# A change to a kernel

A Trainium2 kernel in raw Bass. Each change is traced through the code before it is run; then its result is given, and at the end why.

## The inputs

From the reference program:

~~~python
kernel_name = 'mk_seq_postln_d1_jaxref_r8_28d2cb'
_drawn_inputs = setup_inputs
def setup_inputs(seed: int=0):
    np.random.seed(seed)
    _w = jnp.asarray
    def _L0_attn_setup():
        import jax, jax.numpy as jnp
        import numpy as np
        NUM_HEADS = 16
        D_MODEL = 128
        D_K = D_MODEL // NUM_HEADS
        MAX_SEQ_LEN = 512
        ROPE_BASE = 10000.0
        BATCH = 2
        SEQ_LEN = 256
        def _rope_tables(seq_len, d_k, base=ROPE_BASE):
            theta = 1.0 / base ** (jnp.arange(0, d_k, 2, dtype=jnp.float32) / d_k)
            m = jnp.arange(seq_len, dtype=jnp.float32)
            m_theta = jnp.outer(m, theta)
            ang = jnp.concatenate([m_theta, m_theta], axis=-1)
            return (jnp.cos(ang), jnp.sin(ang))
        def _apply_rope(x, cos, sin):
            d2 = x.shape[-1] // 2
            x1, x2 = (x[..., :d2], x[..., d2:])
            x_flip = jnp.concatenate([-x2, x1], axis=-1)
            return x * cos + x_flip * sin
        key = jax.random.key(seed)
        kx, kq, kk, kv, ko = jax.random.split(key, 5)
        s = 1.0 / np.sqrt(D_MODEL)
        x = jax.random.normal(kx, (BATCH, SEQ_LEN, D_MODEL), dtype=jnp.float32)
        W_Q = jax.random.uniform(kq, (D_MODEL, D_MODEL), jnp.float32, -s, s)
        W_K = jax.random.uniform(kk, (D_MODEL, D_MODEL), jnp.float32, -s, s)
        W_V = jax.random.uniform(kv, (D_MODEL, D_MODEL), jnp.float32, -s, s)
        W_O = jax.random.uniform(ko, (D_MODEL, D_MODEL), jnp.float32, -s, s)
        return {'x': x, 'W_Q': W_Q, 'W_K': W_K, 'W_V': W_V, 'W_O': W_O}
    _L0_attn_in = _L0_attn_setup()
    def _L0_ffn_setup():
        import jax, jax.numpy as jnp
        import numpy as np
        B, S, F, E, K = (4, 128, 128, 8, 2)
        H = 4 * F
        key = jax.random.key(seed)
        ks = jax.random.split(key, 7)
        def xavier(k, shape):
            fan_in, fan_out = (shape[-2], shape[-1])
            scale = jnp.sqrt(6.0 / (fan_in + fan_out))
            return jax.random.uniform(k, shape, jnp.float32, -scale, scale)
        return {'x': jax.random.normal(ks[0], (B, S, F), jnp.float32), 'Wg': xavier(ks[1], (F, E)), 'bg': jnp.zeros((E,), jnp.float32), 'W1': xavier(ks[2], (E, F, H)), 'b1': jnp.zeros((E, H), jnp.float32), 'W2': xavier(ks[3], (E, H, F)), 'b2': jnp.zeros((E, F), jnp.float32)}
    _L0_ffn_in = _L0_ffn_setup()
    _d = {'L0_attn_x': _L0_attn_in['x'], 'L0_attn_W_Q': _L0_attn_in['W_Q'], 'L0_attn_W_K': _L0_attn_in['W_K'], 'L0_attn_W_V': _L0_attn_in['W_V'], 'L0_attn_W_O': _L0_attn_in['W_O'], 'L0_ffn_Wg': _L0_ffn_in['Wg'], 'L0_ffn_bg': _L0_ffn_in['bg'], 'L0_ffn_W1': _L0_ffn_in['W1'], 'L0_ffn_b1': _L0_ffn_in['b1'], 'L0_ffn_W2': _L0_ffn_in['W2'], 'L0_ffn_b2': _L0_ffn_in['b2']}
    _x0 = _d['L0_attn_x']
    _d['L0_attn_x'] = jax.random.normal(jax.random.fold_in(jax.random.key(seed), 1), (4, 1024, 128), dtype=_x0.dtype)
    del _x0
    return _d
def setup_inputs(seed=0):
    import zlib
    import numpy as np
    out = dict(_drawn_inputs(seed))
    spreads = {'L0_ffn_bg': (0.0, 0.1), 'L0_ffn_b1': (0.0, 0.1), 'L0_ffn_b2': (0.0, 0.1)}
    factors = {}
    for name, (base, spread) in spreads.items():
        noise = np.random.default_rng([zlib.crc32(name.encode()), seed]).standard_normal(out[name].shape)
        drawn = base * np.exp(spread * noise) if base else spread * noise
        out[name] = jnp.asarray(drawn.astype(out[name].dtype))
    for name, factor in factors.items():
        out[name] = (out[name] * factor).astype(out[name].dtype)
    return out
~~~

## The kernel

This version passes the check below. Parts that the changes do not touch are left out, as marked.

~~~python
from contextlib import ExitStack
import numpy as np
import concourse.bass as bass
from concourse import mybir
F32 = mybir.dt.float32
BF16 = mybir.dt.bfloat16
ALU = mybir.AluOpType
ACT = mybir.ActivationFunctionType
AX = mybir.AxisListType
P = 128
B, S, D = 4, 1024, 128
H, DK = 16, 8
E, HID = 8, 512
NT = B * S // P
BT = S // P
GH = 4
NG = H // GH
CH = 512
# ... lines 19 to 24 left out
SCALE = float(np.float32(1.0) / np.sqrt(np.float32(DK)))
EPS = 1e-5
GATE_EPS = 1e-8
TL = 8
# ... lines 29 to 34 stand in the diff
def pass_a_items():
    items = []
    for sb in range(BT):
        whole, rest = divmod((sb + 1) * P, CH)
# ... lines 39 to 53 left out
A_ITEMS = pass_a_items()
B_STEPS = pass_b_steps()
NA, NB = len(A_ITEMS), len(B_STEPS)
NU = B * NG
# ... lines 58 to 67 left out
def schedule():
    quota = a_quota()
    ev = []
# ... lines 71 to 77 left out
    def after(bt):
        order = [
            [("T1", bt, 0)], [("T1", bt, 1)], [("WO", bt, 0)], [("WO", bt, 1)],
            [("LNM", bt, 0)], [("LNM", bt, 1)], [("LNV", bt, 0)], [("LNR", bt, 0)], [("LNR", bt, 1)],
            [("LNA", bt, 0)], [("LNA", bt, 1)], [("T2", bt, 0)], [("T2", bt, 1), ("XC", bt)], [("LG", bt)],
            [("RA", bt, 0)], [("RX", bt), ("RS", bt, 0)], [("RB", bt, 0)], [("RB", bt, 1)],
            [("RC", bt, 0)], [("RC", bt, 1)], [("RK", bt)], [("RD", bt, 0)], [("RD", bt, 1)],
            [("RE", bt, 0)], [("RE", bt, 1)], [("RF", bt, 0)], [("RF", bt, 1)],
        ] + [[("SC", bt, i), ("SC", bt, i + 1)] for i in range(0, 2 * BT, 2)] + ([[], [("SW", bt)]] if bt < B - 1 else [])
        plan = {3 + i: events for i, events in enumerate(order)}
        return plan
    for u in range(NU):
        for k in range(NB):
# ... lines 91 to 116 left out
            if k == 2 and u + 2 < NU:
                ev.append(("LOAD", u + 2))
            if k == 5 and u + 1 < NU:
                ev.append(("VX", u + 1))
            if k == A_END + 1 and u + 1 < NU:
# ... lines 122 to 131 stand in the diff
            out.append((e, r))
            r += 1
        else:
            out.append((e, None))
    return out, r
EVENTS, RING_TOTAL = schedule()
# ... lines 138 to 144 stand in the diff
          "LNV": 1, "LNR": 1, "RS": 1, "XC": 1, "RA": 1, "RX": 1, "RB": 1, "RC": 1, "RK": 1, "RD": 1, "RE": 1, "RF": 1, "SC": 1, "SW": 1}
assert RING_BATCH % RING == 0
for turn in range(1, TURNS):
    moved = [((e[0], e[1] + turn * STRIDE[e[0]]) + e[2:], r if r is None else r + turn * RING_BATCH) for e, r in BODY]
# ... lines 149 to 162 left out
def build(nc, xT, x, w, wg, bg, w1, b1, w2, b2,
          cs, ident, halves, maskA, before, tile128, tokens, tiles, first_row, out):
    ctx = ExitStack()
    with ctx:
        def sb(name, shape, dt=F32):
            return ctx.enter_context(nc.sbuf_tensor(name, shape, dt))
        def sem(name):
            return ctx.enter_context(nc.semaphore(name))
        stack = nc.dram_tensor("stack", [2, B, ROWS // 8, H, 8, S], BF16, kind="Internal").ap()
        pairs = nc.dram_tensor("pairs", [(E * CAPT + SPARE) * P, ROW], F32, kind="Internal").ap()
        results = nc.dram_tensor("results", [2 * B * S, D], F32, kind="Internal").ap()
        xT_sb = sb("xT_sb", [P, B * S])
        x_sb = sb("x_sb", [P, NT, D])
# ... lines 176 to 183 left out
        id_sb = sb("id_sb", [P, P])
# ... lines 185 to 192 left out
        region = sb("region", [P, 16384])
        logits = sb("logits", [P, BT, E])
        rt = xT_sb[:, 0:9 * BT * E].rearrange("p (k t e) -> p k t e", k=9, t=BT)
        xr = xT_sb[:, 9 * BT * E:9 * BT * E + 2 * BT * ROW].rearrange("p (t k n) -> p t k n", t=BT, k=2)
        r1 = sb("r1", [P, 8, BT])
        iota_e = sb("iota_e", [P, E])
        before_sb = sb("before_sb", [P, 2, P])
# ... lines 200 to 205 stand in the diff
        cnt = sb("cnt", [P, 2, E, BT])
        small = sb("small", [P, 6, E])
        ends = sb("ends", [P, NTILE, E])
        expert_f = sb("expert_f", [P, 2, NTILE])
        expert = sb("expert", [P, NTILE], mybir.dt.int32)
        tile_at = sb("tile_at", [P, NTILE], mybir.dt.int32)
        slot_f = sb("slot_f", [P, 2, BT])
        slot = sb("slot", [P, 2, BT], mybir.dt.uint32)
        pad_row = sb("pad_row", [P, E], mybir.dt.int32)
# ... lines 215 to 238 left out
        xg = region[:, 13568:13568 + TL * ROW].rearrange("p (b n) -> p b n", b=TL)
        xgT = region[:, 0:256].rearrange("p (b n) -> p b n", b=2)
        hb = region[:, 256:1280].rearrange("p (b n) -> p b n", b=2)
        hg = region[:, 1280:2304].rearrange("p (b n) -> p b n", b=2)
# ... lines 243 to 250 stand in the diff
        rstd = sb("rstd", [P, BT])
        stats_all = sb("stats_all", [P, NT, 6])
        mean_all = sb("mean_all", [P, NT])
        dev_all = sb("dev_all", [P, 3, NT])
        rstd_all = sb("rstd_all", [P, NT])
        shift_all = sb("shift_all", [P, NT])
        banks = ctx.enter_context(nc.psum_tensor("banks", [P, 8, CH], F32))
# ... lines 258 to 263 stand in the diff
        x_in = sem("x_in")
        late_in = sem("late_in")
        fill_set = sem("fill_set")
# ... lines 267 to 282 left out
        ring_read = sem("ring_read")
# ... lines 284 to 288 left out
        pv_done = sem("pv_done")
# ... lines 290 to 304 left out
        route = sem("route")
        spare_in = sem("spare_in")
        pad_ready = sem("pad_ready")
        tiles_ready = sem("tiles_ready")
        slots_ready = sem("slots_ready")
        pairs_out = sem("pairs_out")
        pair_in = [sem(f"pair_in{k}") for k in range(TL)]
        xg_turned = sem("xg_turned")
        xgT_ready = sem("xgT_ready")
# ... lines 314 to 318 left out
        y_read = sem("y_read")
        ys_ready = sem("ys_ready")
        result_out = [sem(f"result_out{k}") for k in range(TL)]
        back_in = [sem(f"back_in{k}") for k in range(B)]
        first_added = sem("first_added")
        scales_ready = sem("scales_ready")
        last_ready = sem("last_ready")
# ... lines 326 to 330 left out
        def _(sp):
# ... lines 332 to 386 left out
            def visit(e, r, at):
# ... lines 388 to 400 left out
                elif e[0] == "MROWS":
                    v = e[1]
                    sp.wait_ge(ring_read, at(RING_OF[("MT", v)] + 1, RING_BATCH))
# ... lines 404 to 406 left out
                    if v == 0:
                        for i in range(2):
                            for part in range(3):
                                sp.wait_ge(stored[i][part], 16 * 2 * (NCH // 2))
                        sp.dma_start(x_sb[:, :, :], x.rearrange("(t p) n -> p t n", p=P)).then_inc(x_in, 16)
                    elif v == 1:
                        sp.wait_ge(iota_done, 3)
# ... lines 414 to 443 stand in the diff
                else:
                    sp.wait_ge(last_ready, 1)
                sp.dma_start(out.rearrange("(b t p) n -> b p t n", b=B, p=P)[b], x_sb[:, b * BT:(b + 1) * BT, :]
                             ).then_inc(out_done, 16)
            sp.wait_ge(out_done, 16 * B)
        @block.tensor
        def _(pe):
            mm = nc.tensor.matmul
# ... lines 452 to 471 left out
            def visit(e, r, at):
# ... lines 473 to 557 left out
                elif kind in ("T1", "WO", "T2"):
                    bt, c = e[1:]
                    if kind == "T1":
                        pe.wait_ge(ring_read, at(RING_OF[("OT", 2 * NG * bt + 2 * NG - 1)] + 1, RING_BATCH))
                    elif kind == "WO":
                        pe.wait_ge(ring_read, at(RING_OF[("T1", bt, c)] + 1, RING_BATCH))
                    else:
                        pe.wait_ge(x1_done, at(2 * bt + c + 1, 2))
                    for t in range(4):
                        cols = slice(t * P, (t + 1) * P)
                        if kind == "T1":
                            last = nc.tensor.transpose(ring[:, bank, cols], attn[:, 4 * c + t, :], id_sb[:, :])
                        elif kind == "WO":
                            last = mm(ring[:, bank, cols], aT[:, c, cols], w_sb[:, 5, :], start=(t == 0), stop=True,
                                      skip_group_check=True)
                        else:
# ... lines 574 to 589 stand in the diff
            def stage_up(turn, k):
                pe.wait_ge(w1e_ready, turn * TL + (k + 1))
                pe.wait_ge(xgT_ready, turn * TL + (k + 1))
# ... lines 593 to 607 stand in the diff
                if c < NCH:
                    i = c % 2
                    act.wait_ge(rotated, c + 1)
                    if c >= 2:
                        act.wait_ge(stored[i][0], 16 * 2 * (c // 2))
                    nc.scalar.copy(parts[:, i, 0, :, :], rem[:, i, 0, :, :]).then_inc(part_done, 1)
                if c == NCH:
                    for k in range(NT // 4):
                        act.wait_ge(v_done, k + 1)
                        nc.scalar.copy(v_sb[:, 4 * k:4 * k + 4, :],
                                       banks[:, k, :].rearrange("p (t n) -> p t n", t=4)).then_inc(v_read, 1)
# ... lines 619 to 624 left out
            def visit(e, r, at):
# ... lines 626 to 633 left out
                elif e[0] == "EV":
# ... lines 635 to 638 left out
                    nc.scalar.copy(ot[:, n % 2, :], pv[:, :]).then_inc(ot_ready, 1)
                elif e[0] == "XC":
                    bt = e[1]
                    act.wait_ge(x1_done, at(2 * bt + 2, 2))
                    nc.scalar.copy(xr[:, :, 1, 0:D], xr[:, :, 0, 0:D]).then_inc(x1_copied, 1)
                    nc.scalar.copy(x_sb[:, bass.ds(at(bt * BT, BT), BT), :], xr[:, :, 0, 0:D]).then_inc(x1_copied, 1)
                elif e[0] == "RX":
                    act.wait_ge(top_in, at(e[1] + 1, 1))
                    nc.scalar.activation(rt[:, 1, :, :], rt[:, 0, :, :], ACT.Exp).then_inc(top_exp, 1)
            walk(act, visit)
            def stage_tx(turn, k):
# ... lines 650 to 662 stand in the diff
                nc.scalar.copy(w1e[:, k % 2, :], w1_sb[:, bass.ds(e, 1), :].rearrange("p a n -> p (a n)")
# ... lines 664 to 673 stand in the diff
                    ins.then_inc(fin_ready, 1)
        @block.vector
        def _(ve):
            v = nc.vector
            link = [0]
            def chain(ins):
                link[0] += 1
                ins.then_inc(dve, 1)
                ve.wait_ge(dve, link[0])
            v.memset(region[:, 0:8192], 0.0).then_inc(stacks_clear, 1)
# ... lines 684 to 735 left out
            def softmax(chain):
                chain(v.tensor_reduce(r1[:, 1, :], rt[:, 1, :, :], AX.X, ALU.add))
                chain(v.reciprocal(r1[:, 2, :], r1[:, 1, :]))
                chain(v.tensor_tensor(rt[:, 2, :, :], rt[:, 1, :, :], bc(r1[:, 2, :]), ALU.mult))
            def choose(r, half, chain):
                src, top = rt[:, 2 + r, :, :], r1[:, 3 + 3 * r, :]
                if half == 0:
                    if r == 0:
                        ve.wait_ge(iota_done, E + 3)
                    chain(v.tensor_reduce(top, src, AX.X, ALU.max))
                    chain(v.tensor_tensor(rt[:, 4, :, :], src, bc(top), ALU.is_equal))
                    chain(v.tensor_tensor(rt[:, 5, :, :], rt[:, 4, :, :], ib, ALU.mult))
                else:
                    chain(v.tensor_reduce(r1[:, 4, :], rt[:, 5, :, :], AX.X, ALU.min))
                    chain(v.tensor_tensor(rt[:, 6 + r, :, :], ib, bc(r1[:, 4, :]), ALU.is_equal))
                    if r == 0:
                        chain(v.scalar_tensor_tensor(rt[:, 3, :, :], rt[:, 6, :, :], -2.0, rt[:, 2, :, :],
                                                     ALU.mult, ALU.add))
                    else:
                        v.tensor_tensor(rt[:, 4, :, :], rt[:, 6, :, :], rt[:, 7, :, :], ALU.add).then_inc(top_mask, 1)
            def weigh(bt, half, chain, at):
                if half == 0:
                    chain(v.tensor_tensor(r1[:, 5, :], r1[:, 3, :], r1[:, 6, :], ALU.add))
                    chain(v.tensor_scalar(r1[:, 5, :], r1[:, 5, :], GATE_EPS, None, ALU.add))
                    chain(v.reciprocal(r1[:, 7, :], r1[:, 5, :]))
                    chain(v.tensor_tensor(xr[:, :, 0, D], r1[:, 3, :], r1[:, 7, :], ALU.mult))
                    chain(v.tensor_tensor(xr[:, :, 1, D], r1[:, 6, :], r1[:, 7, :], ALU.mult))
                else:
                    for w in range(2):
                        chain(v.tensor_copy(xr[:, :, w, D + 1], tokens_sb[:, w, bass.ds(at(bt * BT, BT), BT)]))
            def running_sums(half, chain):
                if half == 0:
                    chain(v.tensor_copy(cnt[:, 0, :, :], ranks[:, 1, :, :].rearrange("p t e -> p e t")))
                for i, sh in enumerate((1, 2, 4)):
                    if (i > 0) == half:
                        src, dst = cnt[:, i % 2, :, :], cnt[:, 1 - i % 2, :, :]
                        chain(v.tensor_copy(dst[:, :, 0:sh], src[:, :, 0:sh]))
                        chain(v.tensor_tensor(dst[:, :, sh:BT], src[:, :, sh:BT], src[:, :, 0:BT - sh], ALU.add))
            def place(half, chain):
                row = rt[:, 5, :, :]
                if half == 0:
                    chain(v.tensor_tensor(row, cnt[:, 1, :, :].rearrange("p e t -> p t e"), ranks[:, 1, :, :],
                                          ALU.subtract))
                    chain(v.tensor_tensor(row, row, ranks[:, 0, :, :], ALU.add))
                    chain(v.tensor_tensor(row, row, next_row[:, :].unsqueeze(1).broadcast_to([P, BT, E]), ALU.add))
                    chain(v.tensor_tensor(next_row[:, :], next_row[:, :], cnt[:, 1, :, BT - 1], ALU.add))
                else:
                    for w in range(2):
# ... lines 784 to 789 stand in the diff
            def visit(e, r, at):
                kind = e[0]
                if r is not None:
                    bank = r % RING
                    ve.wait_ge(ring_full, at(r + 1, RING_BATCH))
                def read(ins):
                    ins.then_inc(ring_read, 1)
                if kind == "A":
# ... lines 798 to 800 left out
                    dst = mx[:, unit % 2, hs, sb_] if t0 == 0 else mx2[:, unit % 2, hs, sb_ - BT // 2]
                    src = ring[:, bank, 0:len(slots) * n].rearrange("p (k n) -> p k n", k=len(slots))
# ... lines 803 to 829 left out
                elif kind in ROUTE_STEPS:
                    bt, half = e[1:]
                    order = list(ROUTE_STEPS)
# ... lines 833 to 861 stand in the diff
                    ve.wait_ge(x_in, 16)
                    read(v.tensor_tensor(y1[:, c, :, :], ring[:, bank, :].rearrange("p (t n) -> p t n", t=4),
                                         x_sb[:, bass.ds(at(bt * BT + 4 * c, BT), 4), :], ALU.add))
                elif kind in ("LNM", "LNV", "LNR"):
                    bt, half = e[1:]
                    done = [bt * PER_LN + {"LNM": half * BT // 2, "LNV": BT, "LNR": BT + 7 + half * 5}[kind]]
                    def step(ins):
                        ins.then_inc(ln, 1)
                        done[0] += 1
                    sync = lambda: ve.wait_ge(ln, at(done[0], PER_LN))
# ... lines 872 to 879 left out
                    else:
                        sync()
                        if half == 0:
                            root_start(rstd[:, :], dev[:, 1, :], step, sync)
                        for _ in range(1 + half):
# ... lines 885 to 890 stand in the diff
                        ve.wait_ge(xr_free, at(bt + 1, 1))
                    for t in range(4):
                        k = 4 * c + t
                        last = v.tensor_scalar(xr[:, k, 0, 0:D], y1[:, c, t, :], mean[:, k:k + 1],
# ... lines 895 to 968 stand in the diff
            pp.memset(fill[:, 0, :], 0.0).then_inc(fill_set, 1)
            pp.memset(fill[:, 1, :], 1.0).then_inc(fill_set, 1)
            pp.memset(pad[:, :], 0.0).then_inc(iota_done, 1)
            pool.wait_ge(iota_done, 1)
            pp.memset(pad[:, D:D + 1], 0.0).then_inc(iota_done, 1)
            pp.memset(pad[:, D + 1:D + 2], NOWHERE).then_inc(iota_done, 1)
            for e in range(E):
                pp.memset(iota_e[:, e:e + 1], float(e - E)).then_inc(iota_done, 1)
            pp.memset(vx[:, :, :, :, :], 0.0).then_inc(vx_set, 1)
# ... lines 978 to 996 left out
            def visit(e, r, at):
# ... lines 998 to 1006 left out
                elif e[0] == "SPLIT":
# ... lines 1008 to 1017 left out
                    pp.tensor_tensor(part[1], rest, none, ALU.add).then_inc(msplit, 1)
                    pool.wait_ge(msplit, at(unit * 4 + 3, 4 * NG))
                    pp.tensor_tensor(part[2], rest, part[1], ALU.subtract).then_inc(msplit, 1)
                elif e[0] == "SC":
                    bt, i = e[1:]
                    if i == 0:
                        pool.wait_ge(x1_copied, at(2 * bt + 2, 2))
                        pool.wait_ge(slots_ready, at(bt + 1, 1))
                        pool.sem_inc(mask_turns, 1)
                    t, w_ = divmod(i, 2)
# ... lines 1028 to 1033 stand in the diff
                    pool.sem_inc(mask_turns, 1)
                    block_ = probs[i % 6][:, :, 0:P]
                    pp.affine_select(out=block_, in_=block_, compare_op=ALU.is_ge, fill=0.0, base=0,
                                     pattern=[[0, 2], [1, P]], channel_multiplier=-1).then_inc(masked, 1)
            walk(pool, visit)
            bound = pool.to_reg(2 * B * S - 1)
            def stage_out(turn, k):
                pool.wait_ge(ys_ready, turn * TL + (k + 1))
                pool.sem_inc(turns_out, 1)
# ... lines 1043 to 1056 stand in the diff
        for stage, n in stages:
            if 0 <= t + n:
                stage(0, t + n)
# ... lines 1060 to 1073 stand in the diff
    from concourse.bass_utils import run_bass_kernel_spmd
    f = lambda a: np.asarray(a)
    x = f(L0_attn_x).reshape(B * S, D)
    flip = np.arange(D).reshape(H, 2, DK // 2)[:, ::-1].reshape(-1)
# ... lines 1078 to 1110 left out
~~~

## The check

Each version is built for the chip and then run in the instruction-level simulator with its race detector on. The run must end, and the outputs must be finite and agree with the reference within bounds. A version can fail by a data race, a semaphore race, a deadlock, NaN or inf, wrong values, a read of memory that it has not written, or a refusal by the build. The simulator fills memory that was never written with NaN and refuses most reads of bytes that still belong to an earlier tile.

## Change 1, to the kernel above

~~~diff
--- before.py
+++ after.py
@@ -29,6 +29,9 @@
 NTILE = -(-(2 * B * S // P + E - 1) // TL) * TL
 CAPT = B * S // P + 1
 SPARE = NTILE - 2 * B * S // P
+EARLY = (2 * (B - 1) * BT - (E - 1)) // TL * TL
+LATE = NTILE - EARLY
+OLD = -(-(2 * (B - 1) * BT + E - 1) // TL) * TL
 ROW = D + 4
 NOWHERE = float(1 << 20)
 RING = 3
@@ -122,10 +125,13 @@
                 ev += [("MT", u + 1), ("MROWS", u + 1)]
             if u >= NG:
                 ev += after(u // NG - 1).get(u % NG * NB + k, [])
+            if u == NU - 1 and k == NB - 2:
+                ev.append(("TA",))
     last = NU * NB - 1
     ev += [("PV", last), ("EV", 2 * NU - 1), ("OT", 2 * NU - 1)]
-    for _, events in sorted(after(B - 1).items()):
-        ev += events
+    ev.append(("END",))
+    for i, (_, events) in enumerate(sorted(after(B - 1).items())):
+        ev += [("TILE", i)] + events
     r, out = 0, []
     for e in ev:
         if e[0] in ("A", "MT", "OT", "T1", "WO", "T2", "LG", "RK"):
@@ -138,7 +144,34 @@
 RING_OF = {e: r for e, r in EVENTS if r is not None}
 MARKS = [i for i, (e, r) in enumerate(EVENTS) if e[0] == "MARK"]
 TURNS = B - 2
-PROLOGUE, BODY, EPILOGUE = EVENTS[:MARKS[0]], EVENTS[MARKS[0]:MARKS[1]], EVENTS[MARKS[TURNS]:]
+END = EVENTS.index((("END",), None))
+PROLOGUE, BODY, EPILOGUE = EVENTS[:MARKS[0]], EVENTS[MARKS[0]:MARKS[1]], EVENTS[MARKS[TURNS]:END]
+def tile_events():
+    groups = []
+    for e, r in EVENTS[END + 1:]:
+        if e[0] == "TILE":
+            groups.append([])
+        else:
+            groups[-1].append((e, r))
+    chain = [g for g in groups if g[0][0][0] != "SC"]
+    plan = {}
+    for i, g in enumerate(chain):
+        plan.setdefault(2 * i // 3, []).extend(g)
+    first = 2 * (len(chain) - 1) // 3 + 1
+    scatters = [e for g in groups if g[0][0][0] == "SC" for e in g]
+    for i, e in enumerate(scatters):
+        plan.setdefault(first + i // 2, []).append(e)
+    for i in range(4):
+        plan.setdefault(first + i, []).append((("TB", i), None))
+    done = max(plan)
+    assert done < EARLY - TL + 2
+    at = OLD + 6
+    for b in range(B - 1):
+        plan.setdefault(at + 3 * b, []).append((("ADD", b), None))
+        plan.setdefault(at + 3 * b + 1, []).append((("SUM", b, 0), None))
+        plan.setdefault(at + 3 * b + 2, []).append((("SUM", b, 1), None))
+    return plan
+TILE_EVENTS = tile_events()
 RING_BATCH = sum(r is not None for _, r in BODY)
 STRIDE = {"A": NG, "SPLIT": NG, "MT": NG, "MROWS": NG, "LOAD": NG, "VX": NG, "MARK": NG, "QK": 2 * NB * NG,
           "PV": NB * NG, "EV": 2 * NG, "OT": 2 * NG, "T1": 1, "WO": 1, "LNM": 1, "LNA": 1, "T2": 1, "LG": 1,
@@ -200,6 +233,9 @@
         tile128_sb = sb("tile128_sb", [P, NT])
         tokens_sb = sb("tokens_sb", [P, 2, NT])
         tiles_sb = sb("tiles_sb", [P, NTILE])
+        done_e = sb("done_e", [P, 4, E])
+        group_n = sb("group_n", [P, 6, 2 * E])
+        group_at = sb("group_at", [P, 2 * E + 1])
         first_row_sb = sb("first_row_sb", [P, E])
         next_row = sb("next_row", [P, E])
         ranks = sb("ranks", [P, 2, BT, E])
@@ -243,8 +279,8 @@
         w1e = region[:, 2304:3328].rearrange("p (b n) -> p b n", b=2)
         yb = region[:, 3328:3584].rearrange("p (b n) -> p b n", b=2)
         ys = region[:, 3584:4608].rearrange("p (b n) -> p b n", b=TL)
-        back = [a[:, i * 2 * BT * D:(i + 1) * 2 * BT * D].rearrange("p (k t n) -> p k t n", k=2, n=D)
-                for a in (xT_sb[:, :], region[:, 0:4096]) for i in range(2)]
+        back = [region[:, 4608 + i * 2 * BT * D:4608 + (i + 1) * 2 * BT * D].rearrange("p (k t n) -> p k t n", k=2, n=D)
+                for i in range(B)]
         stats = sb("stats", [P, BT, 6])
         mean = sb("mean", [P, BT])
         dev = sb("dev", [P, 3, BT])
@@ -258,6 +294,9 @@
         ring = banks[:, 0:RING, :]
         score = banks[:, RING:RING + 4, :].rearrange("p (k w) n -> p k w n", k=2)
         pv = banks[:, RING + 4, :]
+        turned = [banks[:, RING, 0:P], banks[:, RING + 4, 0:P]]
+        hidden = [banks[:, RING + 1 + i, :] for i in range(2)]
+        down = [banks[:, RING + 3, 2 * P * i:2 * P * i + D] for i in range(2)]
         weights_in = sem("weights_in")
         xT_in = [sem(f"xT_in{b}") for b in range(B)]
         loads = sem("loads")
@@ -414,30 +453,45 @@
                         sp.dma_start(pairs[E * CAPT * P:, :].rearrange("(t p) n -> p t n", p=P),
                                      pad[:, :].unsqueeze(1).broadcast_to([P, SPARE, ROW])).then_inc(spare_in, 16)
             walk(sp, visit)
+            def load_pairs(turn, k):
+                t = sp.value_load(tile_at[0:1, bass.ds(turn * TL + k, 1)], min_val=0, max_val=E * CAPT + SPARE - 1)
+                if not (isinstance(turn, int) and turn == 0):
+                    sp.wait_ge(ys_ready, turn * TL + (k + 1 - TL))
+                sp.dma_start(xg[:, k, :], pairs.rearrange("(t p) n -> t p n", p=P)[bass.ds(t, 1)]
+                             .rearrange("o p n -> p (o n)")).then_inc(pair_in[k], 16)
+            def load_back(b):
+                for k in range(2):
+                    sp.dma_start(back[b][:, k, :, :], results[k * B * S + b * S:k * B * S + (b + 1) * S, :]
+                                 .rearrange("(t p) n -> p t n", p=P)).then_inc(back_in[b], 16)
+            sp.wait_ge(tiles_ready, 1)
+            sp.wait_ge(pv_done, NB * (NU - 1))
+            for k in range(TL):
+                load_pairs(0, k)
+            with sp.Fori(1, EARLY // TL - 1) as turn:
+                for k in range(TL):
+                    load_pairs(turn, k)
             sp.wait_ge(pad_ready, 1)
             for e_ in range(E):
                 row = sp.value_load(pad_row[0:1, e_:e_ + 1], min_val=0, max_val=(E * CAPT - 1) * P)
                 sp.dma_start(pairs[bass.ds(row, P), :], pad[:, :]).then_inc(spare_in, 16)
-            sp.wait_ge(tiles_ready, 1)
+            for k in range(TL):
+                load_pairs(EARLY // TL - 1, k)
+            sp.wait_ge(tiles_ready, 2)
             sp.wait_ge(spare_in, 16 * (1 + E))
             sp.wait_ge(pairs_out, 16 * 2 * NT)
-            def load_pairs(turn, k):
-                t = sp.value_load(tile_at[0:1, bass.ds(turn * TL + k, 1)], min_val=0, max_val=E * CAPT + SPARE - 1)
-                if not isinstance(turn, int):
-                    sp.wait_ge(ys_ready, turn * TL + (k + 1 - TL))
-                sp.dma_start(xg[:, k, :], pairs.rearrange("(t p) n -> t p n", p=P)[bass.ds(t, 1)]
-                             .rearrange("o p n -> p (o n)")).then_inc(pair_in[k], 16)
-            for k in range(TL):
-                load_pairs(0, k)
-            with sp.Fori(1, NTILE // TL) as turn:
+            with sp.Fori(EARLY // TL, NTILE // TL - 1) as turn:
                 for k in range(TL):
                     load_pairs(turn, k)
             for k in range(TL):
+                load_pairs(NTILE // TL - 1, k)
+                if k == 1:
+                    for i in range(TL):
+                        sp.wait_ge(result_out[i], 16 * (OLD // TL))
+                if k in (1, 3, 5):
+                    load_back(k // 2)
+            for k in range(TL):
                 sp.wait_ge(result_out[k], 16 * (NTILE // TL))
-            for b in range(B):
-                for k in range(2):
-                    sp.dma_start(back[b][:, k, :, :], results[k * B * S + b * S:k * B * S + (b + 1) * S, :]
-                                 .rearrange("(t p) n -> p t n", p=P)).then_inc(back_in[b], 16)
+            load_back(B - 1)
             for b in range(B):
                 if b < B - 1:
                     sp.wait_ge(fin_ready, b + 1)
@@ -574,16 +628,17 @@
                             last = nc.tensor.transpose(ring[:, bank, cols], xr[:, 4 * c + t, 0, 0:D], id_sb[:, :])
                     last.then_inc(ring_full, 1)
             walk(pe, visit)
-            pe.wait_ge(ring_read, RING_TOTAL)
             pe.wait_ge(tiles_ready, 1)
             pe.wait_ge(late_in, 32)
             def stage_down(turn, k):
+                if first_late(turn, k):
+                    pe.wait_ge(tiles_ready, 2)
                 e = pe.value_load(expert[0:1, bass.ds(turn * TL + k, 1)], min_val=0, max_val=E - 1)
                 pe.wait_ge(gelu_done, turn * TL + (k + 1))
                 if not first_use(turn, k):
                     pe.wait_ge(y_read, turn * TL + (k - 1))
                 for hc in range(HC):
-                    last = mm(banks[:, 6 + k % 2, 0:D], hg[:, k % 2, hc * P:(hc + 1) * P],
+                    last = mm(down[k % 2], hg[:, k % 2, hc * P:(hc + 1) * P],
                               w2_sb[:, bass.ds(e, 1), hc, :].rearrange("p a n -> p (a n)"),
                               start=(hc == 0), stop=(hc == HC - 1))
                 last.then_inc(y_done, 1)
@@ -593,15 +648,15 @@
                 if not first_use(turn, k):
                     pe.wait_ge(hb_ready, turn * TL + (k - 1))
                 for hc in range(HC):
-                    last = mm(banks[:, 2 + k % 2, hc * P:(hc + 1) * P], w1e[:, k % 2, hc * P:(hc + 1) * P],
+                    last = mm(hidden[k % 2][:, hc * P:(hc + 1) * P], w1e[:, k % 2, hc * P:(hc + 1) * P],
                               xgT[:, k % 2, :], start=(hc == 0), stop=(hc == HC - 1), skip_group_check=True)
                 last.then_inc(h_done, 1)
             def stage_tx(turn, k):
                 pe.wait_ge(pair_in[k], turn * 16 + 16)
                 if not first_use(turn, k):
                     pe.wait_ge(xgT_ready, turn * TL + (k - 1))
-                nc.tensor.transpose(banks[:, k % 2, 0:P], xg[:, k, 0:D], id_sb[:, :]).then_inc(xg_turned, 1)
-            pipeline(pe, ((stage_down, 0), (stage_up, 2), (stage_tx, 3)))
+                nc.tensor.transpose(turned[k % 2], xg[:, k, 0:D], id_sb[:, :]).then_inc(xg_turned, 1)
+            pipeline(pe, ((stage_down, 0), (stage_up, 2), (stage_tx, 3)), visit)
         @block.scalar
         def _(act):
             for c in range(NCH + 1):
@@ -650,13 +705,15 @@
                 act.wait_ge(xg_turned, turn * TL + (k + 1))
                 if not first_use(turn, k):
                     act.wait_ge(h_done, turn * TL + (k - 1))
-                nc.scalar.copy(xgT[:, k % 2, :], banks[:, k % 2, 0:P]).then_inc(xgT_ready, 1)
+                nc.scalar.copy(xgT[:, k % 2, :], turned[k % 2]).then_inc(xgT_ready, 1)
             def stage_gelu(turn, k):
                 act.wait_ge(hb_ready, turn * TL + (k + 1))
                 if not first_use(turn, k):
                     act.wait_ge(y_done, turn * TL + (k - 1))
                 nc.scalar.activation(hg[:, k % 2, :], hb[:, k % 2, :], ACT.Gelu_apprx_tanh).then_inc(gelu_done, 1)
             def stage_w1(turn, k):
+                if first_late(turn, k):
+                    act.wait_ge(tiles_ready, 2)
                 e = act.value_load(expert[0:1, bass.ds(turn * TL + k, 1)], min_val=0, max_val=E - 1)
                 if not first_use(turn, k):
                     act.wait_ge(h_done, turn * TL + (k - 1))
@@ -664,10 +721,10 @@
                                ).then_inc(w1e_ready, 1)
             act.wait_ge(tiles_ready, 1)
             act.wait_ge(late_in, 32)
-            pipeline(act, ((stage_tx, 2), (stage_gelu, 1), (stage_w1, 3)))
+            pipeline(act, ((stage_tx, 2), (stage_gelu, 1), (stage_w1, 3)), visit)
             for t in range(NT - BT):
-                if t % (2 * BT) == 0:
-                    act.wait_ge(scales_ready, t // (2 * BT) + 1)
+                if t == 0:
+                    act.wait_ge(scales_ready, 1)
                 ins = nc.scalar.activation(x_sb[:, t, :], x_sb[:, t, :], ACT.Identity, bias=shift_all[:, t:t + 1],
                                            scale=rstd_all[:, t:t + 1])
                 if t % BT == BT - 1:
@@ -784,6 +841,74 @@
                         chain(v.tensor_tensor(rt[:, 8, :, :], rt[:, 6 + w, :, :], row, ALU.mult))
                         chain(v.tensor_reduce(slot_f[:, w, :], rt[:, 8, :, :], AX.X, ALU.add))
                     v.tensor_copy(slot[:, :, :], slot_f[:, :, :]).then_inc(slots_ready, 1)
+            over_e = lambda a, n: a.unsqueeze(2).broadcast_to([P, E, n])
+            over_t = lambda a, n: a.unsqueeze(1).broadcast_to([P, n, a.shape[1]])
+            n_e, ceil_e, rest_e, skip_e = (done_e[:, i, :] for i in range(4))
+            more = ends[:, 0:NT, :].rearrange("p t e -> p e t")
+            def prefix(buf, n):
+                for i, sh in enumerate(1 << j for j in range(n.bit_length() - 1)):
+                    src, dst = buf[:, i, :], buf[:, i + 1, :]
+                    chain(v.tensor_copy(dst[:, 0:sh], src[:, 0:sh]))
+                    chain(v.tensor_tensor(dst[:, sh:n], src[:, sh:n], src[:, 0:n - sh], ALU.add))
+            def early_tiles():
+                ve.wait_ge(route, 2 + (B - 1) * PER_ROUTE)
+                chain(v.tensor_tensor(n_e, next_row[:, :], first_row_sb[:, :], ALU.subtract))
+                chain(v.tensor_tensor(more, over_e(n_e, NT), tile128_sb[:, :].unsqueeze(1).broadcast_to([P, E, NT]),
+                                      ALU.is_gt))
+                chain(v.tensor_reduce(ceil_e, more, AX.X, ALU.add))
+                chain(v.tensor_scalar(n_e, n_e, 1.0 - P, None, ALU.add))
+                chain(v.tensor_tensor(more, over_e(n_e, NT), tile128_sb[:, :].unsqueeze(1).broadcast_to([P, E, NT]),
+                                      ALU.is_gt))
+                chain(v.tensor_reduce(small[:, 0, :], more, AX.X, ALU.add))
+                prefix(small, E)
+                chain(v.tensor_scalar(small[:, 4, :], small[:, 0, :], -1.0, float(CAPT), ALU.mult, ALU.add))
+                early = ends[:, 0:EARLY, :]
+                chain(v.tensor_tensor(early, tiles_sb[:, 0:EARLY].unsqueeze(2).broadcast_to([P, EARLY, E]),
+                                      over_t(small[:, 3, :], EARLY), ALU.is_ge))
+                chain(v.tensor_reduce(expert_f[:, 0, 0:EARLY], early, AX.X, ALU.add))
+                chain(v.tensor_scalar(expert[:, 0:EARLY], expert_f[:, 0, 0:EARLY], float(E - 1), None, ALU.min))
+                chain(v.tensor_tensor(early, early, over_t(small[:, 4, :], EARLY), ALU.mult))
+                chain(v.tensor_reduce(expert_f[:, 1, 0:EARLY], early, AX.X, ALU.add))
+                v.tensor_tensor(tile_at[:, 0:EARLY], expert_f[:, 1, 0:EARLY], tiles_sb[:, 0:EARLY], ALU.add
+                                ).then_inc(tiles_ready, 1)
+                chain(v.tensor_tensor(rest_e, small[:, 0, :], small[:, 3, :], ALU.subtract))
+                chain(v.tensor_scalar(rest_e, rest_e, float(EARLY), 0.0, ALU.add, ALU.max))
+                chain(v.tensor_tensor(skip_e, rest_e, small[:, 0, :], ALU.min))
+                chain(v.tensor_tensor(group_n[:, 0, 0:E], ceil_e, skip_e, ALU.subtract))
+                chain(v.tensor_scalar(small[:, 5, :], first_row_sb[:, :], 1.0 / P, None, ALU.mult))
+                chain(v.tensor_tensor(group_at[:, 0:E], small[:, 5, :], skip_e, ALU.add))
+                chain(v.tensor_tensor(group_at[:, E:2 * E], small[:, 5, :], ceil_e, ALU.add))
+                chain(v.tensor_scalar(group_at[:, 2 * E:2 * E + 1], small[:, 5, E - 1:E], float(CAPT), None, ALU.add))
+                chain(v.tensor_tensor(group_n[:, 5, :], group_at[:, 1:2 * E + 1], group_at[:, 0:2 * E], ALU.subtract))
+            def late_tiles(part):
+                late = ends[:, :, :].rearrange("p t e -> p (t e)")[:, 0:LATE * 2 * E].rearrange(
+                    "p (t e) -> p t e", t=LATE)
+                if part == 0:
+                    ve.wait_ge(route, 2 + B * PER_ROUTE)
+                    v.tensor_copy(pad_row[:, :], next_row[:, :]).then_inc(pad_ready, 1)
+                    chain(v.tensor_tensor(n_e, next_row[:, :], first_row_sb[:, :], ALU.subtract))
+                    chain(v.tensor_tensor(more, over_e(n_e, NT),
+                                          tile128_sb[:, :].unsqueeze(1).broadcast_to([P, E, NT]), ALU.is_gt))
+                    chain(v.tensor_reduce(rest_e, more, AX.X, ALU.add))
+                    chain(v.tensor_tensor(group_n[:, 0, E:2 * E], rest_e, ceil_e, ALU.subtract))
+                elif part == 1:
+                    prefix(group_n, 2 * E)
+                elif part == 2:
+                    chain(v.tensor_tensor(group_n[:, 5, :], group_n[:, 5, :], group_n[:, 0, :], ALU.subtract))
+                    chain(v.tensor_tensor(late, tiles_sb[:, 0:LATE].unsqueeze(2).broadcast_to([P, LATE, 2 * E]),
+                                          over_t(group_n[:, 4, :], LATE), ALU.is_ge))
+                    chain(v.tensor_reduce(expert_f[:, 0, EARLY:NTILE], late, AX.X, ALU.add))
+                    chain(v.scalar_tensor_tensor(expert_f[:, 1, EARLY:NTILE], late[:, :, E - 1], -float(E),
+                                                 expert_f[:, 0, EARLY:NTILE], ALU.mult, ALU.add))
+                    chain(v.tensor_scalar(expert[:, EARLY:NTILE], expert_f[:, 1, EARLY:NTILE], float(E - 1), None,
+                                          ALU.min))
+                else:
+                    chain(v.tensor_tensor(late, late, over_t(group_n[:, 5, :], LATE), ALU.mult))
+                    chain(v.tensor_reduce(expert_f[:, 0, EARLY:NTILE], late, AX.X, ALU.add))
+                    chain(v.tensor_tensor(expert_f[:, 1, EARLY:NTILE], expert_f[:, 0, EARLY:NTILE],
+                                          skip_e[:, 0:1].broadcast_to([P, LATE]), ALU.add))
+                    v.tensor_tensor(tile_at[:, EARLY:NTILE], expert_f[:, 1, EARLY:NTILE], tiles_sb[:, 0:LATE], ALU.add
+                                    ).then_inc(tiles_ready, 1)
             ROUTE_STEPS = {"RA": (1,), "RS": (3,), "RB": (3, 3), "RC": (3, 2), "RD": (5, 2), "RE": (3, 4), "RF": (4, 4)}
             PER_ROUTE = sum(sum(n) for n in ROUTE_STEPS.values())
             PER_LN = BT + 7 + 5 + 6
@@ -833,29 +958,29 @@
                     first = 2 + bt * PER_ROUTE + sum(sum(ROUTE_STEPS[q]) for q in order[:order.index(kind)])
                     first += sum(ROUTE_STEPS[kind][:half])
                     done = [first]
-                    def chain(ins):
+                    def link_route(ins):
                         ins.then_inc(route, 1)
                         done[0] += 1
                         ve.wait_ge(route, at(done[0], PER_ROUTE))
                     if kind == "RA":
                         ve.wait_ge(ring_read, at(RING_OF[("LG", bt)] + 1, RING_BATCH))
-                        chain(v.tensor_reduce(r1[:, 0, :], logits[:, :, :], AX.X, ALU.max))
+                        link_route(v.tensor_reduce(r1[:, 0, :], logits[:, :, :], AX.X, ALU.max))
                         v.tensor_tensor(rt[:, 0, :, :], logits[:, :, :], bc(r1[:, 0, :]), ALU.subtract
                                         ).then_inc(top_in, 1)
                     elif kind == "RS":
                         ve.wait_ge(top_exp, at(bt + 1, 1))
-                        softmax(chain)
+                        softmax(link_route)
                     elif kind == "RB":
-                        choose(0, half, chain)
+                        choose(0, half, link_route)
                     elif kind == "RC":
-                        choose(1, half, chain)
+                        choose(1, half, link_route)
                     elif kind == "RD":
-                        weigh(bt, half, chain, at)
+                        weigh(bt, half, link_route, at)
                     elif kind == "RE":
                         ve.wait_ge(ring_read, at(RING_OF[("RK", bt)] + 1, RING_BATCH))
-                        running_sums(half, chain)
+                        running_sums(half, link_route)
                     else:
-                        place(half, chain)
+                        place(half, link_route)
                     assert done[0] - first == ROUTE_STEPS[kind][half], (kind, done[0] - first)
                 elif kind == "WO":
                     bt, c = e[1:]
@@ -885,6 +1010,20 @@
                             root_step(rstd[:, :], dev[:, 1, :], nwt[:, :], step, sync)
                     if kind == "LNR" and half == 1:
                         assert done[0] == (bt + 1) * PER_LN
+                elif kind == "TA":
+                    early_tiles()
+                elif kind == "TB":
+                    late_tiles(e[1])
+                elif kind == "ADD":
+                    b = e[1]
+                    mine = slice(b * BT, (b + 1) * BT)
+                    ve.wait_ge(first_added, b + 1)
+                    chain(v.tensor_tensor(x_sb[:, mine, :], x_sb[:, mine, :], back[b][:, 1, :, :], ALU.add))
+                elif kind == "SUM":
+                    b, half = e[1:]
+                    for t in range(b * BT + half * BT // 2, b * BT + (half + 1) * BT // 2):
+                        link[0] += 1
+                        v.bn_stats(stats_all[:, t, :], x_sb[:, t, :]).then_inc(dve, 1)
                 elif kind == "LNA":
                     bt, c = e[1:]
                     if c == 0:
@@ -895,74 +1034,53 @@
                                                rstd[:, k:k + 1], ALU.subtract, ALU.mult)
                     last.then_inc(x1_done, 1)
             walk(ve, visit)
-            ve.wait_ge(route, 2 + B * PER_ROUTE)
-            v.tensor_copy(pad_row[:, :], next_row[:, :]).then_inc(pad_ready, 1)
-            chain(v.tensor_tensor(small[:, 5, :], next_row[:, :], first_row_sb[:, :], ALU.subtract))
-            more = ends[:, 0:NT, :].rearrange("p t e -> p e t")
-            chain(v.tensor_tensor(more, small[:, 5, :].unsqueeze(2).broadcast_to([P, E, NT]),
-                                  tile128_sb[:, :].unsqueeze(1).broadcast_to([P, E, NT]), ALU.is_gt))
-            chain(v.tensor_reduce(small[:, 0, :], more, AX.X, ALU.add))
-            for i, sh in enumerate((1, 2, 4)):
-                src, dst = small[:, i, :], small[:, i + 1, :]
-                chain(v.tensor_copy(dst[:, 0:sh], src[:, 0:sh]))
-                chain(v.tensor_tensor(dst[:, sh:E], src[:, sh:E], src[:, 0:E - sh], ALU.add))
-            chain(v.tensor_scalar(small[:, 4, :], small[:, 0, :], -1.0, float(CAPT), ALU.mult, ALU.add))
-            chain(v.tensor_tensor(ends[:, :, :], tiles_sb[:, :].unsqueeze(2).broadcast_to([P, NTILE, E]),
-                                  small[:, 3, :].unsqueeze(1).broadcast_to([P, NTILE, E]), ALU.is_ge))
-            chain(v.tensor_reduce(expert_f[:, 0, :], ends[:, :, :], AX.X, ALU.add))
-            chain(v.tensor_scalar(expert[:, :], expert_f[:, 0, :], float(E - 1), None, ALU.min))
-            chain(v.tensor_tensor(ends[:, :, :], ends[:, :, :],
-                                  small[:, 4, :].unsqueeze(1).broadcast_to([P, NTILE, E]), ALU.mult))
-            chain(v.tensor_reduce(expert_f[:, 1, :], ends[:, :, :], AX.X, ALU.add))
-            v.tensor_tensor(tile_at[:, :], expert_f[:, 1, :], tiles_sb[:, :], ALU.add).then_inc(tiles_ready, 1)
             def stage_b1(turn, k):
+                if first_late(turn, k):
+                    ve.wait_ge(tiles_ready, 2)
                 e = ve.value_load(expert[0:1, bass.ds(turn * TL + k, 1)], min_val=0, max_val=E - 1)
                 ve.wait_ge(h_done, turn * TL + (k + 1))
                 if not first_use(turn, k):
                     ve.wait_ge(gelu_done, turn * TL + (k - 1))
                 by_chunk = lambda a: a.rearrange("p (c n) -> p c n", c=HC)
-                v.tensor_tensor(by_chunk(hb[:, k % 2, :]), by_chunk(banks[:, 2 + k % 2, :]),
+                v.tensor_tensor(by_chunk(hb[:, k % 2, :]), by_chunk(hidden[k % 2]),
                                 b1_sb[:, bass.ds(e, 1), :].rearrange("p a c -> p (a c)").unsqueeze(2).broadcast_to(
                                     [P, HC, P]), ALU.add).then_inc(hb_ready, 1)
             def stage_y(turn, k):
                 e = ve.value_load(expert[0:1, bass.ds(turn * TL + k, 1)], min_val=0, max_val=E - 1)
                 ve.wait_ge(y_done, turn * TL + (k + 1))
-                v.tensor_tensor(yb[:, k % 2, :], banks[:, 6 + k % 2, 0:D],
+                v.tensor_tensor(yb[:, k % 2, :], down[k % 2],
                                 b2_sb[:, bass.ds(e, 1), :].rearrange("p a n -> p (a n)"), ALU.add).then_inc(y_read, 1)
                 if not (isinstance(turn, int) and turn == 0):
                     ve.wait_ge(result_out[k], turn * 16)
                 v.tensor_copy(dest[:, k, :], xg[:, k, D + 1:D + 2])
                 ve.wait_ge(y_read, turn * TL + (k + 1))
                 v.tensor_scalar(ys[:, k, :], yb[:, k % 2, :], xg[:, k, D:D + 1], None, ALU.mult).then_inc(ys_ready, 1)
-            pipeline(ve, ((stage_y, 0), (stage_b1, 2)))
-            ve.wait_ge(dve, link[0])
+            pipeline(ve, ((stage_y, 0), (stage_b1, 2)), visit)
             def step6(ins):
                 link[0] += 1
                 ins.then_inc(dve, 1)
             sync6 = lambda: ve.wait_ge(dve, link[0])
-            for half in range(2):
-                ts = slice(half * BT * 2, (half + 1) * BT * 2)
-                for b in (2 * half, 2 * half + 1):
-                    mine = slice(b * BT, (b + 1) * BT)
-                    ve.wait_ge(first_added, b + 1)
-                    chain(v.tensor_tensor(x_sb[:, mine, :], x_sb[:, mine, :], back[b][:, 1, :, :], ALU.add))
-                    for t in range(b * BT, (b + 1) * BT):
-                        step6(v.bn_stats(stats_all[:, t, :], x_sb[:, t, :]))
+            def scales(ts):
+                mean_, dev_, rstd_ = mean_all[:, ts], dev_all[:, :, ts], rstd_all[:, ts]
                 sync6()
-                mean_, dev_, rstd_ = mean_all[:, ts], dev_all[:, :, ts], rstd_all[:, ts]
                 moments(stats_all[:, ts, :], mean_, dev_, step6, sync6)
                 step6(v.tensor_scalar(dev_[:, 1, :], dev_[:, 0, :], 1.0 / D, EPS, ALU.mult, ALU.add))
                 sync6()
                 root_start(rstd_, dev_[:, 1, :], step6, sync6)
                 for _ in range(3):
                     root_step(rstd_, dev_[:, 1, :], dev_[:, 2, :], step6, sync6)
-                v.scalar_tensor_tensor(shift_all[:, ts], mean_, -1.0, rstd_, ALU.mult, ALU.mult
-                                       ).then_inc(scales_ready, 1)
-                if half == 1:
-                    for t in range(NT - BT, NT):
-                        ins = v.tensor_scalar(x_sb[:, t, :], x_sb[:, t, :], mean_all[:, t:t + 1],
-                                              rstd_all[:, t:t + 1], ALU.subtract, ALU.mult)
-                    ins.then_inc(last_ready, 1)
+            old = slice(0, NT - BT)
+            scales(old)
+            v.scalar_tensor_tensor(shift_all[:, old], mean_all[:, old], -1.0, rstd_all[:, old], ALU.mult, ALU.mult
+                                   ).then_inc(scales_ready, 1)
+            visit(("ADD", B - 1), None, None)
+            visit(("SUM", B - 1, 0), None, None)
+            visit(("SUM", B - 1, 1), None, None)
+            scales(slice(NT - BT, NT))
+            for t in range(NT - BT, NT):
+                ins = v.tensor_scalar(x_sb[:, t, :], x_sb[:, t, :], mean_all[:, t:t + 1],
+                                      rstd_all[:, t:t + 1], ALU.subtract, ALU.mult)
+            ins.then_inc(last_ready, 1)
         @block.gpsimd
         def _(pool):
             pp = nc.gpsimd
@@ -1028,6 +1146,11 @@
                     pp.indirect_dma_start(out=pairs, out_offset=bass.IndirectOffsetOnAxis(
                                               ap=slot[:, w_, t:t + 1], axis=0),
                                           in_=xr[:, t, w_, :], in_offset=None).then_inc(pairs_out, 16)
+                elif e[0] == "ADD":
+                    b = e[1]
+                    pool.wait_ge(back_in[b], 32)
+                    mine = x_sb[:, b * BT:(b + 1) * BT, :]
+                    pp.tensor_tensor(mine, mine, back[b][:, 0, :, :], ALU.add).then_inc(first_added, 1)
                 elif e[0] == "QK" and diagonal(e[1] // 2 % NB):
                     i = e[1]
                     pool.wait_ge(exp_done, at(i + 1, 2 * NB * NG))
@@ -1043,14 +1166,13 @@
                 pp.indirect_dma_start(out=results, out_offset=bass.IndirectOffsetOnAxis(ap=dest[:, k, :], axis=0),
                                       in_=ys[:, k, :], in_offset=None, bounds_check=bound,
                                       oob_is_err=False).then_inc(result_out[k], 16)
-            pipeline(pool, ((stage_out, 0),))
-            for b in range(B):
-                pool.wait_ge(back_in[b], 32)
-                mine = x_sb[:, b * BT:(b + 1) * BT, :]
-                pp.tensor_tensor(mine, mine, back[b][:, 0, :, :], ALU.add).then_inc(first_added, 1)
+            pipeline(pool, ((stage_out, 0),), visit)
+            visit(("ADD", B - 1), None, None)
 def first_use(turn, k):
     return isinstance(turn, int) and turn == 0 and k < 2
-def pipeline(eng, stages):
+def first_late(turn, k):
+    return isinstance(turn, int) and turn * TL + k == EARLY
+def pipeline(eng, stages, visit):
     lead = max(n for _, n in stages)
     turns = NTILE // TL
     for t in range(-lead, 0):
@@ -1060,14 +1182,22 @@
     def whole(turn):
         for k in range(TL):
             for stage, n in stages:
-                stage(turn + (k + n) // TL, (k + n) % TL)
-    whole(0)
-    with eng.Fori(1, turns - 1) as turn:
-        whole(turn)
-    for k in range(TL):
-        for stage, n in stages:
-            if k + n < TL:
-                stage(turns - 1, k + n)
+                if not isinstance(turn, int) or turn * TL + k + n < NTILE:
+                    stage(turn + (k + n) // TL, (k + n) % TL)
+            if isinstance(turn, int):
+                for e, r in TILE_EVENTS.get(turn * TL + k, []):
+                    visit(e, r, lambda n, stride: n)
+    single = {i // TL for i in TILE_EVENTS} | {EARLY // TL - 1, turns - 1}
+    turn = 0
+    while turn < turns:
+        if turn in single:
+            whole(turn)
+            turn += 1
+        else:
+            end = min(i for i in single if i > turn)
+            with eng.Fori(turn, end) as i:
+                whole(i)
+            turn = end
 def kernel(L0_attn_x, L0_attn_W_Q, L0_attn_W_K, L0_attn_W_V, L0_attn_W_O, L0_ffn_Wg, L0_ffn_bg,
            L0_ffn_W1, L0_ffn_b1, L0_ffn_W2, L0_ffn_b2):
     import concourse.bacc as bacc
~~~

### Trace

1. Hunks in order.
 - Constants: EARLY, LATE, OLD.
 - Schedule: a TA event in the last unit, an END marker, and TILE markers around batch 3's tail.
 - `tile_events` places that tail, TB, ADD and SUM inside the tile pipeline.
 - New SBUF: `done_e`, `group_n`, `group_at`.
 - `back` moves to region columns 4608 to 12799.
 - PSUM: `turned`, `hidden`, `down` replace banks 0/1, 2/3, 6/7.
 - SP: loads split into early and late, and `load_back` issued early.
 - PE, ACT, VE: `first_late` waits, new bank names, `visit` passed to `pipeline`.
 - VE: `early_tiles`, `late_tiles`, `link_route`, ADD/SUM, `scales`.
 - Pool: ADD. `pipeline` runs some turns singly.

2. Constants. NTILE = ceil(71/8)*8 = 72, SPARE = 8, EARLY = 41//8*8 = 40, LATE = 32, OLD = 56, turns = 9. The non-SC chain has 27 groups, so `2 * i // 3` runs 0 to 17 and `first` = 18. The 16 scatters fall on 18 to 25 and TB on 18 to 21. `done` = 25 < 34 holds. ADD falls on 62, 65, 68, and SUM on 63, 64, 66, 67, 69, 70. `single` = {0,1,2,3,4,7,8}, leaving one loop over turns 5 and 6. All events lie in integer turns, so no chain count sits inside a loop.

3. Is the early table sound? Batches 0 to 2 give 6144 pairs. Full tiles number at least (6144 - 8*127)/128, just over 40, so 40 full tiles always exist. `n_e + 1 - 128 > 128t` counts exactly floor(n/128). `prefix(small, 8)` makes 3 doublings into index 3; `prefix(group_n, 16)` makes 4 into index 4. `skip_e` is min(full, max(0, 40 - earlier tiles)). Late groups are ceil - skip, then final ceil - ceil. `group_at` differences less counts give the start jumps. A late tile past all 16 groups maps to 8*33 onward, the spare rows, and its expert is clamped to 7. The view `late` needs 32*16 = 512 of 576 elements. These values hold together.

4. Does PE read `expert[40]` before it is written? `stage_down(5, 0)` is reached with a loop register, so `first_late` is false there. However `stage_up(5, 0)` ran in turn 4, k = 6, waiting on `w1e_ready` 41, and ACT's `stage_w1(5, 0)` had `act.wait_ge(tiles_ready, 2)`. That orders it.

5. Can the merged tail deadlock? At position j, PE runs down(j), up(j+2), tx(j+3), then its events. VE runs y(j) and b1(j+2), needing only down(j) and up(j+2), which PE issues before its events. ACT runs tx(j+2), gelu(j+1), w1(j+3), then XC or RX. Every event waits on same-position or earlier work. SP waits on `pad_ready` from position 18, before ys 25 is needed for load(4,0). `tiles_ready` 2 comes at 21 and the last scatter at 25, while tile 40 is wanted at 37. On turn 8, load(8,1) wants ys 58, then the result wait covers tiles to 55, then `load_back(0)`, needed at 62. No cycle appears.

6. Are the result semaphores met by unordered increments? SP waits `result_out[i]` at 112. Turn 7's scatter on that semaphore needs `stage_y`'s `ve.wait_ge(result_out[k], turn * 16)`, also 112, before `ys_ready`. So it cannot add early. The final 144 is the full count.

7. Early `load_pairs` reads `pairs` after `tiles_ready` 1 and `pv_done`; the printed wait on `pairs_out` now stands after them. The SW handler, which may carry the wait for batches 0 to 2, is left out. Whether batch 3's tail buffers alias region columns 0 to 4607 is left out too. Neither is decided here.

8. PSUM, bank by bank. `turned` is banks 3 and 7, `hidden` 4 and 5, `ring` 0 to 2: each is its own bank per parity. `down = [banks[:, RING + 3, 2 * P * i:2 * P * i + D] ...]` puts both parities in bank 6, columns 0 to 127 and 256 to 383, all four quadrants. The old code used `banks[:, 6 + k % 2, 0:D]`, two banks. Accumulation is unharmed: PE finishes tile k's four matmuls before tile k+1's `start`, which clears bits and not data.

9. Can PE write `down[1]` while VE reads `down[0]`? Take tile 0 and tile 1.
 - VE: `ve.wait_ge(y_done, 1)`, then reads bank 6 and increments `y_read` to 1.
 - PE: after down(0) come up(2), tx(3) and the two T1 events of position 0, then down(1), which waits `gelu_done` 2. `first_use(0, 1)` skips the `y_read` wait.
 - A middle tile 10: the wait is `y_read` 9, meaning tile 8 was read; nothing names tile 9.
 - The last tile 71 waits `y_read` 70, tile 69; tile 70's read stays open.

10. Does another wait order it? down(k+1) needs gelu(k+1), which needs hb(k+1); VE issues that b1 right after y(k-1), before y(k). up(k+2) waits `hb_ready` k+1, xgT and w1e of tile k+2. ACT's w1(k+2) and tx(k+2) wait on h_done and xg_turned, both PE's. tx(k+3) waits xgT of tile k+1 and a pair load, which depends on ys of tile k-5. None includes `y_read` of tile k. At a position with a tail event, a later wait may order one pair; position 30 has no event, so there y(30) and down(31) stay unordered.

11. Consequence. The Trainium skill's PSUM page states that a TensorE write and a VectorE read of one bank and quadrant collide even at disjoint columns, without arbitration, and that a guard belongs on the bank. The `y_read` guard is by parity, hence by column. This is an unordered PE write and VE read in bank 6.

12. Remaining places. `link_route` frees the name `chain` for ADD. SUM's bn_stats increments are covered by the next chain wait. The final scale is read after `scales` as the removed form read `rstd_`. The new SBUF is 580 bytes per partition.

13. Weighing. Arithmetic, event order and semaphores close. The bank-6 conflict recurs on most tiles by ordering, though actual overlap depends on timing; the hidden `pairs_out` wait would be of the same kind. The forecast is a data race reported as a PSUM bank conflict between `stage_down` and `stage_y`.

Verdict before the run: it fails with a data race (chance of passing: 27 in 100).

### Result

The version failed with a data race.

~~~text
PsumBankConflict: PSUM bank conflict (core 0): PE WRITE(banks) and the earlier DVE READ(banks) both use PSUM bank 6, partitions 0-31, and nothing orders them: the earlier instruction is DVE instruction #1043 and engine PE is only synchronized with DVE instructions through #1042.
Prior Instruction I-13940 : DVE TensorTensor out=[dt.float32@region_set+3328:[[16384, 128], [1, 128]]] in=[dt.float32@banks_set+3072:[[4096, 128], [1, 128]], dt.float32@b2_sb_set:R[DVE_tmp_13945][[1024, 128], [1, 128]]] op=AluOpType.add  update:S[y_read]++1
Current Instruction I-5778 :  PE Matmult out=[dt.float32@banks_set+3328:[[4096, 128], [1, 128]]] in=[dt.float32@w2_sb_set:R[PE_tmp_5776][[4096, 128], [1, 128]], dt.float32@region_set+1792:[[16384, 128], [1, 128]]] start_tensor_calc=True stop_tensor_calc=False tile_size=(128, 128) tile_position=(0, 0) 
~~~

## Trying a fix

Steps 8 to 11 found it. DVE #1043 is `stage_y` reading `down[0]` at 3072 and incrementing `y_read`; the PE matmul writes `down[1]` at 3328, also bank 6, with DVE known only through #1042. `stage_down` must wait for the preceding tile's `y_read`, starting with tile 1.

~~~diff
--- before.py
+++ after.py
@@ -636,6 +636,6 @@
                 e = pe.value_load(expert[0:1, bass.ds(turn * TL + k, 1)], min_val=0, max_val=E - 1)
                 pe.wait_ge(gelu_done, turn * TL + (k + 1))
-                if not first_use(turn, k):
-                    pe.wait_ge(y_read, turn * TL + (k - 1))
+                if not (isinstance(turn, int) and turn == 0 and k == 0):
+                    pe.wait_ge(y_read, turn * TL + k)
                 for hc in range(HC):
                     last = mm(down[k % 2], hg[:, k % 2, hc * P:(hc + 1) * P],
~~~

Before tile k is written, `y_read` must reach k, so tile k-1 has left bank 6. Its read needs only work that PE issued earlier and comes before the `result_out` wait in `stage_y`, so no cycle appears. The next `y_read` increment needs the guarded matmul's `y_done`. No count or space grows. The risk is a later fault that the first one hid, in batch 3's tail, `load_back` or the left-out buffer aliases. Chance of passing: 77 in 100.

The patched version passed the check.

The run confirms that waiting for the preceding tile's read closes the bank-6 conflict and adds no deadlock; the patched version was not run on a chip. It cures the fault and gives up the overlap of that read with the next `stage_down`. The forecast's "needs only work that PE issued earlier" is too narrow: in VE's queue the read also stands behind the previous tile's `ve.wait_ge(result_out[k], turn * 16)`, which needs Pool's scatter.

## Why change 1 failed

The deciding rule is from the Trainium skill's PSUM page: guard by bank × quadrant, not by address. Before the change, `banks[:, 6 + k % 2, 0:D]` gave each parity its own bank, so a wait reaching two tiles back sufficed. A chip could be affected too, whenever the two accesses overlap in time: the page measures error 1004 and wrong reads for TensorE writes overlapping VectorE reads, disjoint columns included.

The trace in hindsight. Steps 8 to 10 decided it, and they hold: one bank for both parities, a `y_read` guard that reaches two tiles back, and, for the reported pair, no other wait covering the adjacent read.

Step 5 is wrong that VE's `stage_y` and `stage_b1` need only down(j) and up(j+2): `stage_b1` also waits for `gelu_done`, and `stage_y` from turn 1 on waits for `result_out[k]`, which needs Pool's scatter. Its finding of no cycle stands: the patched version ran to the end.

Step 7 left two doubts resting on left-out lines: the `pairs_out` order for early loads and aliasing of the low region columns. The patched version touches neither and passed, so the check raised no fault there. Step 12's scale read likewise depends on an unprinted `root_step`.

To carry over. When double-buffered matmul outputs are repacked into one PSUM bank at different columns of the same quadrants, check that some wait orders the other buffer's reader before the PE's write, because a wait that reaches two tiles back is enough by itself only for buffers in separate banks or separate quadrants.
